# A change to a kernel

A Trainium2 kernel in Tile. Each change is traced through the code before it is run; then its result is given, and at the end why.

## The inputs

From the reference program:

~~~python
kernel_name = 'mk_macaron_d4_jaxref_r8_4f9ed2'
~~~

The reference program's inputs, by name, type and shape:

~~~text
L0_attn_x: float32 [4, 256, 256]
L0_attn_w_qkv: float32 [256, 768]
L0_attn_w_out: float32 [256, 256]
L0_attn_ln_scale: float32 [16]
L0_attn_ln_bias: float32 [16]
L0_ffn_lut: float32 [16]
L0_ffn_gate_idx: int32 [688, 256]
L0_ffn_up_idx: int32 [688, 256]
L0_ffn_down_idx: int32 [256, 688]
L1_attn_freqs: float32 [256, 32, 2]
L1_attn_wq_w: float32 [2048, 256]
L1_attn_wq_b: float32 [2048]
L1_attn_wkv_a_w: float32 [64, 256]
L1_attn_wkv_b_w: float32 [4096, 64]
L1_attn_norm_w: float32 [64]
L1_attn_out_w: float32 [256, 2048]
L1_attn_out_b: float32 [256]
L1_ffn_W_router: float32 [256, 8]
L1_ffn_We_gate: float32 [8, 256, 176]
L1_ffn_We_up: float32 [8, 256, 176]
L1_ffn_We_down: float32 [8, 176, 256]
L1_ffn_Ws_gate: float32 [256, 352]
L1_ffn_Ws_up: float32 [256, 352]
L1_ffn_Ws_down: float32 [352, 256]
L2_attn_Wq: float32 [256, 2048]
L2_attn_Wk: float32 [256, 2048]
L2_attn_Wv: float32 [256, 2048]
L2_attn_Wa: float32 [256, 16]
L2_attn_ba: float32 [16]
L2_attn_Wb: float32 [256, 16]
L2_attn_bb: float32 [16]
L2_attn_Wg: float32 [256, 2048]
L2_attn_Wo: float32 [2048, 256]
L2_attn_qcw: float32 [2048, 4]
L2_attn_qcb: float32 [2048]
L2_attn_kcw: float32 [2048, 4]
L2_attn_kcb: float32 [2048]
L2_attn_vcw: float32 [2048, 4]
L2_attn_vcb: float32 [2048]
L2_attn_ln_w: float32 [128]
L2_attn_ln_b: float32 [128]
L2_ffn_gate_w: float32 [64, 256]
L2_ffn_gate_up_proj: float32 [64, 256, 192]
L2_ffn_down_proj: float32 [64, 96, 256]
L2_ffn_shared_gate_w: float32 [192, 256]
L2_ffn_shared_up_w: float32 [192, 256]
L2_ffn_shared_down_w: float32 [256, 192]
L3_attn_wq: float32 [256, 256]
L3_attn_wk: float32 [256, 64]
L3_attn_wv: float32 [256, 64]
L3_attn_wo: float32 [256, 256]
L3_attn_wiq: float32 [256, 16]
L3_attn_wik: float32 [256, 16]
L3_attn_cwa: float32 [16]
L3_attn_cwb: float32 [16]
L3_ffn_w_up_q: int32 [1024, 256]
L3_ffn_w_up_scale: float32 [1024, 4]
L3_ffn_b_up: float32 [1024]
L3_ffn_w_up_lora_a: float32 [256, 16]
L3_ffn_w_up_lora_b: float32 [16, 1024]
L3_ffn_w_down_q: int32 [256, 1024]
L3_ffn_w_down_scale: float32 [256, 16]
L3_ffn_b_down: float32 [256]
L3_ffn_w_down_lora_a: float32 [1024, 16]
L3_ffn_w_down_lora_b: float32 [16, 256]
~~~

## The kernel

This version passes the check below. Parts that the changes do not touch are left out, as marked.

~~~python
from contextlib import ExitStack, contextmanager
from types import SimpleNamespace
import numpy as np
import concourse.bass as bass
import concourse.tile as tile
from concourse import mybir
F32 = mybir.dt.float32
I32 = mybir.dt.int32
U32 = mybir.dt.uint32
AF = mybir.ActivationFunctionType
ALU = mybir.AluOpType
AX = mybir.AxisListType
PSUM = bass.MemoryType.PSUM
DRAM = bass.MemoryType.DRAM
P = 128
B, S, D = 4, 256, 256
T = B * S
NT = T // P
KC = D // P
HALF = 512
SLOT = 4096
NEG = -1.0e30
def _constants():
    parts, at, n = [], {}, 0
# ... lines 25 to 27 left out
        at[name] = (n, n + a.shape[1])
# ... lines 29 to 35 left out
    put("iota", np.tile(np.arange(64.0), (P, 1)))
# ... lines 37 to 58 left out
    put("spread", (expert == p[:, None, None] % 32) & (tile_of < 11))
    return np.concatenate(parts, 1), at
CONSTS, CONST_AT = _constants()
class Maker:
    def __init__(self, tc, io, ctx):
        self.tc, self.nc, self.io = tc, tc.nc, io
        nc = self.nc
        pool = lambda name, bufs, **kw: ctx.enter_context(tc.tile_pool(name=name, bufs=bufs, **kw))
        self.const = pool("const", 1)
        self.resid = pool("resid", 1)
        self.turn = 0
        self.ident = self.table(self.const, "ident")
        self.eps5 = self.const.tile([P, 1], F32, name="eps5")
        nc.gpsimd.memset(self.eps5, 1e-5)
# ... lines 73 to 80 stand in the diff
        t = pool.tile([P, b - a], F32, name=f"t_{name}", bufs=1)
        self.nc.sync.dma_start(out=t, in_=self.io.consts[:, a:b])
        return t
    @contextmanager
    def banks(self, mm, tr, acc):
        assert mm + tr + acc <= 8
        with ExitStack() as ctx:
            pool = lambda name, bufs: ctx.enter_context(self.tc.tile_pool(name=name, bufs=bufs, space=PSUM))
            self.psum, self.pacc = pool("psum", mm) if mm else None, pool("pacc", acc)
            self.ptr = pool("ptr", tr) if tr else None
            yield
    def mm_bank(self):
        return self.psum.tile([P, 512], F32, name="mmb")
    def tr_bank(self):
        if self.ptr is None:
            return self.mm_bank()
        return self.ptr.tile([P, 512], F32, name="trb")
    def acc_bank(self):
        return self.pacc.tile([P, 512], F32, name="accb")
    def slot(self, n):
        assert n <= SLOT
        t = self.wts.tile([P, SLOT], F32, name="slot")
        return t[:, :n]
    def mm(self, out, pairs, **kw):
        last = len(pairs) - 1
        for i, (a, b) in enumerate(pairs):
            self.nc.tensor.matmul(out=out, lhsT=a, rhs=b, start=i == 0, stop=i == last, **kw)
    def tr(self, out, in_):
        n = in_.shape[0]
        self.nc.tensor.transpose(out, in_, self.ident[:n, :n])
    def copy(self, out, in_):
        self.turn ^= 1
        if self.turn:
            self.nc.vector.tensor_copy(out, in_)
        else:
            self.nc.scalar.copy(out, in_)
    def xk(self, k, t):
        return self.xT[t // 4][:, k, (t % 4) * P : (t % 4 + 1) * P]
    def row_bcast(self, pool, ap, n, name):
        t = pool.tile([P, n], F32, name=name)
        self.nc.sync.dma_start(out=t, in_=ap.partition_broadcast(P))
        return t
    def norm(self, keep=None):
        nc, tc = self.nc, self.tc
        with tc.tile_pool(name="norm", bufs=2) as wk:
            mv = wk.tile([P, NT, 2], F32, name="mv")
            for t in range(NT):
                st = wk.tile([P, 6], F32, name="st")
                nc.vector.bn_stats(st, self.x[t])
                nc.vector.bn_aggr(mv[:, t, :], st)
            sd = wk.tile([P, NT], F32, name="sd")
            nc.scalar.activation(sd, mv[:, :, 1], AF.Sqrt, bias=self.eps5)
            rs = wk.tile([P, NT], F32, name="rs")
            nc.vector.reciprocal(rs, sd)
            for t in range(NT):
                xn = keep[t] if keep is not None else wk.tile([P, D], F32, name="xn", bufs=3)
                nc.vector.tensor_scalar(xn, self.x[t], mv[:, t, 0:1], rs[:, t : t + 1], ALU.subtract, ALU.mult)
                tb = self.tr_bank()
                for k in range(KC):
                    self.tr(tb[:, k * P : (k + 1) * P], xn[:, k * P : (k + 1) * P])
                self.copy(
# ... lines 142 to 158 stand in the diff
    parts, live, turn, more = iter(parts), [], 0, True
    while more or live:
        if more and len(live) < width and (not live or turn >= apart):
            new = next(parts, None)
            more = new is not None
            if more:
                live.append(new)
                turn = 0
        turn += 1
        for g in list(live):
            if next(g, live) is live:
                live.remove(g)
        yield
# ... lines 172 to 180 stand in the diff
    s = m.slot(2 * 768 + 4 * 256 + 6 * 256)
    w.qkv = s[:, : 2 * 768].rearrange("p (k o) -> p k o", k=2)
    w.o = s[:, 2 * 768 : 2 * 768 + 1024].rearrange("p (g o) -> p g o", g=4)
    w.d = s[:, 2 * 768 + 1024 :].rearrange("p (f o) -> p f o", f=6)
# ... lines 185 to 241 stand in the diff
            h = m.gated(
# ... lines 243 to 254 stand in the diff
    m.norm()
    with ExitStack() as ctx:
        pool = lambda name, bufs, **kw: ctx.enter_context(m.tc.tile_pool(name=name, bufs=bufs, **kw))
        one, wk, pairs = pool("l0a1", 1), pool("l0a", 2), pool("l0s", 2, space=PSUM)
        cos, sin = (m.table(one, n).rearrange("p (i d) -> p i d", i=2) for n in ("cos_h", "sin_h"))
        heads = lambda a, n: a.unsqueeze(1).to_broadcast([P, 32, n])
        dims = lambda a: a.unsqueeze(2).to_broadcast([P, 32, 16])
        ones = one.tile([P, 32], F32, name="ones")
        nc.gpsimd.memset(ones, 1.0)
        pads = [one.tile([P, 32, 32], F32, name=f"pad{i}") for i in range(3)]
# ... lines 265 to 268 left out
        def tokens(b, i):
# ... lines 270 to 275 left out
            raw = wk.tile([P, 32, 16], F32, name="raw")
# ... lines 277 to 280 left out
            sw = wk.tile([P, 32, 16], F32, name="sw")
# ... lines 282 to 288 left out
            sq = wk.tile([P, 32, 16], F32, name="sw")
            nc.scalar.activation(sq, r, AF.Square)
            yield
            sd = wk.tile([P, 32], F32, name="sd")
# ... lines 293 to 314 left out
        def group(b, g):
            while count.started < 4 * b + g or b not in made or made[b][2] < 2:
                yield
            qT, kT, _ = made[b]
# ... lines 319 to 360 left out
        def parts():
# ... lines 362 to 367 left out
        staggered(parts(), width=8, apart=1)
def router(m, wk, wr, experts, keep):
# ... lines 370 to 373 left out
    wide = lambda a: a.unsqueeze(2).to_broadcast([P, NT, experts])
# ... lines 375 to 384 left out
    idx = wk.tile([P, NT, 8], U32, name="r_idx")
    for t in range(NT):
        nc.vector.max(val[:, t, :], e[:, t, :])
        nc.vector.max_index(idx[:, t, :], val[:, t, :], e[:, t, :])
    at = wk.tile([P, NT, keep], F32, name="r_at")
    nc.vector.tensor_copy(at, idx[:, :, :keep])
    return val, at
def l1_ffn_weights(m):
    nc, io = m.nc, m.io
    w = SimpleNamespace()
    a, b, c = (m.slot(4096) for _ in range(3))
# ... lines 396 to 401 stand in the diff
        nc.sync.dma_start(
            out=t[:, :, 1408:], in_=getattr(io, f"L1_ffn_Ws_{name}").rearrange("(k p) f -> p k f", p=P)
        )
    for name, t in (("gate", w.g), ("up", w.u)):
        for k in range(KC):
            nc.sync.dma_start(
                out=t[:, k, :1408].rearrange("p (e f) -> p e f", e=8),
                in_=getattr(io, f"L1_ffn_We_{name}").rearrange("e (k p) f -> k p e f", p=P)[k],
            )
    shared = io.L1_ffn_Ws_down
    nc.sync.dma_start(out=w.d[:, 11:13, :], in_=shared[:256].rearrange("(n p) d -> p n d", p=P))
    nc.sync.dma_start(out=w.d[:96, 13, :], in_=shared[256:])
    nc.sync.dma_start(out=w.d[:, :11, :], in_=io.L1_ffn_We_down.rearrange("e f d -> (e f) d").rearrange("(n p) d -> p n d", p=P))
    return w
def l1_ffn(m, w):
    nc = m.nc
# ... lines 418 to 425 stand in the diff
        def shares():
            val, at = router(m, wk, w.r, 8, 2)
            each = [one([P, NT, 8], f"share{i}") for i in range(2)]
            wide = lambda a, i: a[:, :, i : i + 1].to_broadcast([P, NT, 8])
            for i, e in enumerate(each):
                nc.vector.tensor_tensor(e, iota, wide(at, i), ALU.is_equal)
                nc.vector.tensor_tensor(e, e, wide(val, i), ALU.mult)
            four = lambda e: e.unsqueeze(2).to_broadcast([P, NT, 4, 8])
            nc.vector.tensor_tensor(comb4[:, :, :, :8], four(each[0]), four(each[1]), ALU.add)
# ... lines 435 to 440 left out
        def feature(half, f):
            n = 96 if f == 13 else P
            cols = slice(f * P, f * P + n)
# ... lines 444 to 447 left out
            sg = wk.tile([P, HALF], F32, name="sg", bufs=3)
# ... lines 449 to 456 left out
        def down(half, q, h):
            o = m.acc_bank()
            m.mm(o[:, :D], [(a[:, q * P : (q + 1) * P], w.d[: a.shape[0], f, :]) for f, a in sorted(h.items())])
            m.add_to_x(half * 4 + q, o[:, :D], 0.5)
# ... lines 461 to 475 left out
def l1_attn_weights(m, stage):
    nc, io = m.nc, m.io
# ... lines 478 to 485 left out
    scale = float(np.float32(1.0) / np.sqrt(np.float32(128)))
    one = lambda shape, name: stage.tile(shape, F32, name=name, bufs=1)
    fr, bq, len2 = one([16, 32, 2], "fr"), one([16, P], "bq"), one([16, P], "len2")
    a, cols = one([64, D], "a"), one([P, 2, 16], "cols")
# ... lines 490 to 495 left out
        rows = slice(512 * g, 512 * g + 512)
# ... lines 497 to 518 left out
        tb = m.tr_bank()
# ... lines 520 to 560 left out
def l1_attn(m, w):
    nc = m.nc
    m.norm()
    with ExitStack() as ctx:
        pool = lambda name, bufs, **kw: ctx.enter_context(m.tc.tile_pool(name=name, bufs=bufs, **kw))
        one, wk, scores = pool("l1a1", 1), pool("l1a", 3), pool("l1s", 2, space=PSUM)
# ... lines 567 to 572 left out
        raw, sq = one.tile([P, NT, 64], F32, name="raw"), one.tile([P, NT, 64], F32, name="sq")
        nc.vector.tensor_copy(raw, lp)
        nc.scalar.activation(sq, lp, AF.Square)
        sd = one.tile([P, NT], F32, name="sd")
        nc.vector.tensor_reduce(sd, sq, AX.X, ALU.add)
        nc.scalar.activation(sd, sd, AF.Sqrt, bias=m.eps6, scale=1.0 / 64)
# ... lines 579 to 585 left out
        for half in range(2):
# ... lines 587 to 591 left out
        def unit(b, p):
            half, at = b // 2, b % 2 * S
# ... lines 594 to 648 left out
        staggered((unit(b, p) for b in range(B) for p in range(8)), width=6, apart=1)
def l2_tables(m):
    nc = m.nc
    got = []
    with m.tc.tile_pool(name="zeros", bufs=1) as wk:
        zero = wk.tile([P, D + 64], F32, name="zero")
        nc.gpsimd.memset(zero, 0.0)
        for i in range(2):
            parts = m.dram.tile([T * 6 + P, D], F32, name=f"parts{i}")
            table = m.dram.tile([T + P, D + 64], F32, name=f"table{i}")
            nc.sync.dma_start(out=table[T:, :], in_=zero)
            for t in range(NT):
                nc.sync.dma_start(
                    out=parts[t * 6 * P : (t + 1) * 6 * P, :].rearrange("(p k) d -> p k d", k=6),
                    in_=zero[:, :D].unsqueeze(1).to_broadcast([P, 6, D]),
                )
            got.append((table, parts))
    return got
def l2_ffn_weights(m):
    nc, io = m.nc, m.io
    w = SimpleNamespace()
    w.r = m.small.tile([P, KC, 64], F32, name="l2_router")
    w.sg = m.small.tile([P, KC, 192], F32, name="l2_sg")
    w.su = m.small.tile([P, KC, 192], F32, name="l2_su")
    w.sd = m.small.tile([96, 2, D], F32, name="l2_sd")
    with m.tc.tile_pool(name="l2w", bufs=1) as wk:
        a = wk.tile([64, D], F32, name="a")
        nc.sync.dma_start(out=a, in_=io.L2_ffn_gate_w)
        tb = m.tr_bank()
# ... lines 678 to 680 left out
        for src, out in ((io.L2_ffn_shared_gate_w, w.sg), (io.L2_ffn_shared_up_w, w.su)):
# ... lines 682 to 684 left out
            for k in range(KC):
                for f in range(2):
                    m.tr(tb[:, k * 192 + f * 96 : k * 192 + f * 96 + 96], a[:, f, k * P : (k + 1) * P])
# ... lines 688 to 690 left out
        tb = m.tr_bank()
        for f in range(2):
            for c in range(2):
# ... lines 694 to 700 stand in the diff
    with ExitStack() as ctx:
        pool = lambda name, bufs, **kw: ctx.enter_context(m.tc.tile_pool(name=name, bufs=bufs, **kw))
        one = pool("l2f1", 1)
        slot = [one.tile([P, 32], I32, name=n) for n in ("source", "target")]
        with m.tc.tile_pool(name="l2r", bufs=1) as wk:
            tile_ = lambda shape, name: wk.tile(shape, F32, name=name)
            base, starts, number = (m.table(wk, n) for n in ("base", "starts", "number"))
            xs = tile_([P, NT, D + E], "xs")
            m.norm(keep=[xs[:, t, :D] for t in range(NT)])
# ... lines 710 to 753 left out
            nc.vector.tensor_scalar(q, v, 0.125, -0.4375, ALU.mult, ALU.add)
            nc.vector.tensor_scalar(q, q, 8388608.0, None, ALU.add)
            nc.vector.tensor_scalar(q, q, -8388608.0, None, ALU.add)
            nc.vector.tensor_scalar(s, q, -1.0, float(T), ALU.mult, ALU.add)
            nc.vector.tensor_copy(slot[0], s)
            nc.vector.scalar_tensor_tensor(f, q, -8.0, v, ALU.mult, ALU.add)
            nc.vector.scalar_tensor_tensor(f, s, float(K), f, ALU.mult, ALU.add)
            nc.vector.tensor_scalar(s, q, 0.0, number, ALU.is_equal, ALU.mult)
# ... lines 762 to 774 stand in the diff
        def experts(g):
            if g % 2 == 0:
                weights["gu"] = m.slot(3072).rearrange("p (e k i) -> p e k i", e=8, k=KC)
# ... lines 778 to 781 left out
            if g % 4 == 0:
                weights["down"] = m.slot(4096)[:96].rearrange("p (e d) -> p e d", e=16)
# ... lines 784 to 786 left out
            gu, down = weights["gu"], weights["down"]
            rows = []
            for i in range(2):
                r = wk.tile([P, D + E], F32, name="rows", bufs=10)
# ... lines 791 to 801 left out
            xT = wk.tile([P, 2, KC, P], F32, name="gx")
# ... lines 803 to 813 left out
            sg = wk.tile([P, 2, 96], F32, name="sg4")
# ... lines 815 to 831 left out
            for i in range(2):
                for j in range(2):
                    half = slice(64 * j, 64 * j + 64)
                    m.mm(op[half, i, :], [(hT[:, i, half], down[:, 4 * (g % 4) + 2 * i + j, :])])
            os = wk.tile([P, 2, D], F32, name="os", bufs=3)
            m.copy(os, op)
            for i in range(2):
                ins = nc.gpsimd.indirect_dma_start(
                    out=parts, out_offset=bass.IndirectOffsetOnAxis(ap=slot[1][:, 2 * g + i : 2 * g + i + 1], axis=0),
                    in_=os[:, i, :], in_offset=None,
                )
                m.tc.declare_no_dep(ins.ins, group=spread, reason="rows of different slots are different rows")
# ... lines 844 to 849 stand in the diff
                out=got.rearrange("p k d -> p (k d)"),
                in_=parts[t * K * P : (t + 1) * K * P, :].rearrange("(p k) d -> p (k d)", k=K),
            )
# ... lines 853 to 855 left out
            nc.vector.tensor_reduce(y, got.rearrange("p k d -> p d k"), AX.X, ALU.add)
            m.add_to_x(t, y, 0.5)
def l2_attn_weights(m):
    nc, io = m.nc, m.io
    w = SimpleNamespace()
    w.ab = m.small.tile([P, KC, 32], F32, name="l2_ab")
    w.ba = m.small.tile([16, 1], F32, name="l2_ba")
    for i, n in enumerate("ab"):
        nc.sync.dma_start(
            out=w.ab[:, :, 16 * i : 16 * i + 16], in_=getattr(io, f"L2_attn_W{n}").rearrange("(k p) h -> p k h", p=P)
        )
    nc.sync.dma_start(out=w.ba, in_=io.L2_attn_ba.unsqueeze(1))
    w.bb = m.row_bcast(m.small, io.L2_attn_bb, 16, "l2_bb")
    w.ln = m.small.tile([P, 2], F32, name="l2_ln")
    nc.sync.dma_start(out=w.ln[:, 0:1], in_=io.L2_attn_ln_w.unsqueeze(1))
    nc.sync.dma_start(out=w.ln[:, 1:2], in_=io.L2_attn_ln_b.unsqueeze(1))
    nc.vector.tensor_scalar(w.ln, w.ln, 0.5, None, ALU.mult)
    w.conv = m.small.tile([P, 3, 5, 16], F32, name="l2_conv")
    with m.tc.tile_pool(name="l2aw", bufs=1) as wk:
        tb = m.tr_bank()
        for i, n in enumerate("qkv"):
            taps = wk.tile([16, P, 4], F32, name=f"taps{i}")
            nc.sync.dma_start(out=taps, in_=getattr(io, f"L2_attn_{n}cw").rearrange("(h p) j -> h p j", h=16))
            bias = wk.tile([16, P], F32, name=f"bias{i}")
            nc.sync.dma_start(out=bias, in_=getattr(io, f"L2_attn_{n}cb").rearrange("(h p) -> h p", h=16))
            for j in range(5):
                at = (i * 5 + j) * 16
                m.tr(tb[:, at : at + 16], taps[:, :, j] if j < 4 else bias)
        m.copy(w.conv, tb[:, :240].rearrange("p (i j h) -> p i j h", i=3, j=5))
    return w
def l2_attn(m, w):
    nc, io = m.nc, m.io
    m.norm()
    C, G = P, 4
    AHEAD = 11
    ident = m.ident
    with ExitStack() as ctx:
        pool = lambda name, bufs, **kw: ctx.enter_context(m.tc.tile_pool(name=name, bufs=bufs, **kw))
        one = pool("l2a1", 1)
# ... lines 895 to 905 left out
        with m.tc.tile_pool(name="l2a0", bufs=1) as pre:
# ... lines 907 to 945 left out
        wk = pool("l2a", 2)
        rows = lambda q, n=32: slice(q * n, q * n + n)
        def block(a, n, odd):
# ... lines 949 to 1044 left out
        def head(h, half, wq, wv):
# ... lines 1046 to 1087 left out
            att = wk.tile([P, G, C], F32, name="att")
# ... lines 1089 to 1127 left out
            for b in range(2):
                at = slice((2 * b + 1) * C, (2 * b + 2) * C)
# ... lines 1130 to 1152 left out
        def finish(half, g, wg, wo):
            while done.get((half, g), 0) < 4:
                yield
            o, sd = outs[half, g], sums[half, g]
# ... lines 1157 to 1179 left out
        def ends(g):
            wg = wk.tile([P, KC, 512], F32, name="wg", bufs=1)
# ... lines 1182 to 1192 left out
        def all_heads(g):
# ... lines 1194 to 1196 left out
            def parts():
# ... lines 1198 to 1205 left out
        for _ in ahead(0):
            pass
        for g in range(4):
            live = [all_heads(g)] + ([ahead(g + 1)] if g < 3 else [])
            while live:
                for a in list(live):
                    if next(a, live) is live:
                        live.remove(a)
def l3_ffn_weights(m):
    nc, io = m.nc, m.io
    w = SimpleNamespace()
# ... lines 1217 to 1242 stand in the diff
            )
            nc.sync.dma_start(
                out=sc.rearrange("p (c g) -> p c g", c=rows),
                in_=getattr(io, f"L3_ffn_w_{name}_scale").rearrange("(c p) g -> p c g", p=P),
            )
            nc.vector.scalar_tensor_tensor(
# ... lines 1249 to 1295 stand in the diff
    s = m.slot(768 + 512)
    w.qkv = s[:, :768].rearrange("p (k f) -> p k f", k=KC)
    w.o = s[:, 768:].rearrange("p (k f) -> p k f", k=KC)
    for name, a, b in (("wq", 0, 256), ("wk", 256, 320), ("wv", 320, 384)):
        nc.sync.dma_start(out=w.qkv[:, :, a:b], in_=getattr(io, f"L3_attn_{name}").rearrange("(k p) f -> p k f", p=P))
    nc.sync.dma_start(out=w.o, in_=io.L3_attn_wo.rearrange("(k p) f -> p k f", p=P))
    w.c = m.small.tile([64, 2], F32, name="l3_c")
    for i, n in enumerate("ab"):
        for h in range(4):
            nc.sync.dma_start(out=w.c[16 * h : 16 * h + 16, i : i + 1], in_=getattr(io, f"L3_attn_cw{n}").unsqueeze(1))
    return w
def softmax(m, wk, e, src, scale, name):
    nc = m.nc
    p, g, n = src.shape
    wide = lambda a: a.unsqueeze(2).to_broadcast([p, g, n])
    st = wk.tile([p, g], F32, name=name + "_m")
# ... lines 1312 to 1317 stand in the diff
    nc.vector.tensor_tensor(e, e, wide(sm), ALU.mult)
# ... lines 1319 to 1325 stand in the diff
        cw = one.tile([64, 2, 4], F32, name="cw")
        for i in range(2):
            nc.vector.tensor_scalar(cw[:, i, :], diag[:64, :4, 0], w.c[:, i : i + 1], None, ALU.mult)
# ... lines 1329 to 1335 stand in the diff
            for i in range(2):
# ... lines 1337 to 1351 stand in the diff
                    m.tr(tb[:, g * P : (g + 1) * P], flat[:, g * P : (g + 1) * P])
# ... lines 1353 to 1381 stand in the diff
            for g in range(2):
                m.mm(
                    ps[:, 16 * g : 16 * g + 16],
                    [(kw[:, i, 2 * g : 2 * g + 2].rearrange("p a c d -> p (a c d)"), block[:, i, 0, :]) for i in range(2)],
                )
            m.mm(
                ps[:, 64:128],
                [(block[:, i].rearrange("p h s -> p (h s)"), vw[:, i].rearrange("p h d -> p (h d)")) for i in range(2)],
            )
            for g in range(2):
                nc.vector.tensor_tensor(
                    ck[:, g], ps[:, 16 * g : 16 * g + 16].unsqueeze(1).to_broadcast([P, 8, 16]), diag, ALU.mult
                )
                nc.vector.tensor_tensor(
                    cv[:, g],
# ... lines 1397 to 1402 stand in the diff
                for g in range(2):
                    m.mm(
                        ps[:, g * P : (g + 1) * P],
# ... lines 1406 to 1426 stand in the diff
        nc = m.nc
        slots = lambda: tc.tile_pool(name="wts", bufs=6)
        m.dram = ctx.enter_context(tc.tile_pool(name="dram", bufs=1, space=DRAM))
        with tc.tile_pool(name="small2", bufs=1) as small2:
            with slots() as m.wts:
# ... lines 1432 to 1467 stand in the diff
def build(inputs):
    import concourse.bacc as bacc
    nc = bacc.Bacc("TRN2", target_bir_lowering=False, num_devices=1)
    io, arrays = SimpleNamespace(), {}
    def give(name, a):
        arrays[f"in_{name}_dram"] = a
        return nc.dram_tensor(f"in_{name}_dram", a.shape, mybir.dt.from_np(a.dtype), kind="ExternalInput").ap()
# ... lines 1475 to 1482 left out
    io.consts = give("consts", CONSTS)
    out = nc.dram_tensor("out_0_dram", (B, S, D), F32, kind="ExternalOutput").ap()
    io.out = out.rearrange("b s d -> (b s) d")
# ... lines 1486 to 1493 left out
~~~

## The check

Each version is built for the chip and then run in the instruction-level simulator with its race detector on. The run must end, and the outputs must be finite and agree with the reference within bounds. A version can fail by a data race, a semaphore race, a deadlock, NaN or inf, wrong values, a read of memory that it has not written, or a refusal by the build. The simulator fills memory that was never written with NaN and refuses most reads of bytes that still belong to an earlier tile. Tile gives a tile its slot at its first write; tiles of one tag take their slots in the order in which the code first writes them, while other ready work may be reordered; a deadlock over slots is found when the kernel is built.

## Change 1, to the kernel above

~~~diff
--- before.py
+++ after.py
@@ -73,8 +73,6 @@
         self.eps6 = self.const.tile([P, 1], F32, name="eps6")
         nc.gpsimd.memset(self.eps6, 1e-6)
         self.x = [self.resid.tile([P, D], F32, name=f"x{t}") for t in range(NT)]
-        for t in range(NT):
-            nc.sync.dma_start(out=self.x[t], in_=io.x[t * P : (t + 1) * P, :])
         self.xT = [self.resid.tile([P, KC, HALF], F32, name=f"xT{h}") for h in range(2)]
     def table(self, pool, name):
         a, b = CONST_AT[name]
@@ -142,17 +140,19 @@
                     self.xT[t // 4][:, :, (t % 4) * P : (t % 4 + 1) * P],
                     tb[:, : KC * P].rearrange("p (k t) -> p k t", k=KC),
                 )
-    def gated(self, wk, half, wg, wu, sizes, name):
-        nc = self.nc
-        h = wk.tile([P, len(sizes), HALF], F32, name=name)
+    def gated(self, wk, half, wg, wu, sizes, name, between=iter(())):
+        nc, hs = self.nc, []
         for f, n in enumerate(sizes):
             g, u = self.mm_bank(), self.mm_bank()
             self.mm(g[:n], [(wg(k, f), self.xT[half][:, k, :]) for k in range(KC)])
             self.mm(u[:n], [(wu(k, f), self.xT[half][:, k, :]) for k in range(KC)])
             sg = wk.tile([P, HALF], F32, name="sg")
             nc.scalar.activation(sg[:n], g[:n], AF.Silu)
-            nc.vector.tensor_tensor(h[:n, f, :], sg[:n], u[:n], ALU.mult)
-        return h
+            h = wk.tile([P, HALF], F32, name=name, bufs=len(sizes) + 3)
+            nc.vector.tensor_tensor(h[:n], sg[:n], u[:n], ALU.mult)
+            hs.append(h)
+            next(between, None)
+        return hs
     def add_to_x(self, t, got, scale):
         self.nc.vector.scalar_tensor_tensor(self.x[t], got, scale, self.x[t], ALU.mult, ALU.add)
 def turns(parts, width, apart):
@@ -172,9 +172,23 @@
 def staggered(parts, width, apart):
     for _ in turns(parts, width, apart):
         pass
-def l0_weights(m):
+def l0_weights(m, wk, early):
     nc, io = m.nc, m.io
     w = SimpleNamespace()
+    lut = m.row_bcast(wk, io.L0_ffn_lut, 16, "lut")
+    idx = {}
+    for name in ("gate", "up"):
+        src = getattr(io, f"L0_ffn_{name}_idx")
+        t = idx[name] = early.tile([P, 6, 256], I32, name=f"idx_{name}")
+        nc.gpsimd.memset(t[:, 5, :], 0)
+        nc.sync.dma_start(out=t[:, :3, :], in_=src[:384, :].rearrange("(c p) d -> p c d", p=P))
+        nc.sync.dma_start(out=t[:, 3:5, :], in_=src[384:640, :].rearrange("(c p) d -> p c d", p=P))
+        nc.sync.dma_start(out=t[:48, 5, :], in_=src[640:, :])
+        if name == "gate":
+            for i in range(NT):
+                nc.sync.dma_start(out=m.x[i], in_=io.x[i * P : (i + 1) * P, :])
+    t = idx["down"] = wk.tile([P, 2, 688], I32, name="idx_down")
+    nc.sync.dma_start(out=t, in_=io.L0_ffn_down_idx.rearrange("(c p) d -> p c d", p=P))
     s = m.slot(2 * 688 * 2)
     w.g = s[:, : 2 * 688].rearrange("p (k o) -> p k o", k=2)
     w.u = s[:, 2 * 688 :].rearrange("p (k o) -> p k o", k=2)
@@ -185,57 +199,60 @@
     w.ln = m.const.tile([P, 2], F32, name="l0_ln")
     nc.gpsimd.memset(w.ln, 0.0)
     nc.gpsimd.memset(w.o, 0.0)
-    with m.tc.tile_pool(name="l0w", bufs=1) as wk:
-        lut = m.row_bcast(wk, io.L0_ffn_lut, 16, "lut")
-        idx = []
-        for name in ("gate", "up"):
-            src = getattr(io, f"L0_ffn_{name}_idx")
-            t = wk.tile([P, 6, 256], I32, name=f"idx_{name}")
-            nc.gpsimd.memset(t[:, 5, :], 0)
-            nc.sync.dma_start(out=t[:, :5, :], in_=src[:640, :].rearrange("(c p) d -> p c d", p=P))
-            nc.sync.dma_start(out=t[:48, 5, :], in_=src[640:, :])
-            idx.append(t.rearrange("p c d -> p (c d)"))
-        t = wk.tile([P, 2, 688], I32, name="idx_down")
-        nc.sync.dma_start(out=t, in_=io.L0_ffn_down_idx.rearrange("(c p) d -> p c d", p=P))
-        idx.append(t.rearrange("p c d -> p (c d)"))
-        nc.sync.dma_start(out=w.qkv, in_=io.L0_attn_w_qkv.rearrange("(k p) o -> p k o", p=P))
-        for j in range(4):
-            rows = slice(32 * j, 32 * j + 16)
-            nc.sync.dma_start(out=w.o[rows], in_=io.L0_attn_w_out.rearrange("(g j d) o -> j d g o", j=4, d=16)[j])
-            for i, name in enumerate(("scale", "bias")):
-                nc.sync.dma_start(out=w.ln[rows, i : i + 1], in_=getattr(io, f"L0_attn_ln_{name}").unsqueeze(1))
-        nat = []
-        for n, t in enumerate(idx):
-            width = t.shape[1]
-            a = wk.tile([P, width], F32, name=f"nat{n}")
-            for c in range(16):
-                if c == 0:
-                    nc.vector.tensor_scalar(a, t, 0.0, lut[:, 0:1], ALU.is_equal, ALU.mult)
-                    continue
-                e = wk.tile([P, 1536], F32, name="one", bufs=2)
-                nc.vector.tensor_scalar(e[:, :width], t, float(c), lut[:, c : c + 1], ALU.is_equal, ALU.mult)
-                nc.vector.tensor_tensor(a, a, e[:, :width], ALU.add)
-            nat.append(a)
-        for a, out in ((nat[0], w.g), (nat[1], w.u)):
-            a = a.rearrange("p (c d) -> p c d", c=6)
+    nc.sync.dma_start(out=w.qkv, in_=io.L0_attn_w_qkv.rearrange("(k p) o -> p k o", p=P))
+    for j in range(4):
+        rows = slice(32 * j, 32 * j + 16)
+        nc.sync.dma_start(out=w.o[rows], in_=io.L0_attn_w_out.rearrange("(g j d) o -> j d g o", j=4, d=16)[j])
+        for i, name in enumerate(("scale", "bias")):
+            nc.sync.dma_start(out=w.ln[rows, i : i + 1], in_=getattr(io, f"L0_attn_ln_{name}").unsqueeze(1))
+    step = wk.tile([P, 8], F32, name="step")
+    nc.vector.tensor_tensor(step, lut[:, 1::2], lut[:, ::2], ALU.subtract)
+    def decode(t):
+        n = t.shape[1]
+        bits = []
+        for i in range(4):
+            bit = wk.tile([P, 768], I32, name=f"bit{i}", bufs=2 if i == 0 else 1)
+            nc.vector.tensor_scalar(bit[:, :n], t, 1 << i, None, ALU.bitwise_and)
+            bits.append(bit[:, :n])
+        def choose(i, at):
+            if i == 0:
+                v = wk.tile([P, 768], F32, name="leaf", bufs=7)[:, :n]
+                nc.scalar.activation(
+                    v, bits[0], AF.Identity, bias=lut[:, 2 * at : 2 * at + 1], scale=step[:, at : at + 1]
+                )
+                return v
+            v, other = choose(i - 1, 2 * at), choose(i - 1, 2 * at + 1)
+            nc.vector.copy_predicated(v, bits[i], other)
+            return v
+        return choose(3, 0)
+    def rows_of(name, out):
+        for i in range(2):
+            a = decode(idx[name][:, 3 * i : 3 * i + 3, :].rearrange("p c d -> p (c d)")).rearrange("p (c d) -> p c d", c=3)
             for k in range(KC):
-                for c0, n in ((0, 4), (4, 2)):
-                    tb = m.tr_bank()
-                    for c in range(c0, c0 + n):
-                        r = P if c < 5 else 48
-                        m.tr(tb[:, (c - c0) * P : (c - c0) * P + r], a[:r, c, k * P : (k + 1) * P])
-                    cols = min(n * P, 688 - c0 * P)
-                    m.copy(out[:, k, c0 * P : c0 * P + cols], tb[:, :cols])
-        a = nat[2].rearrange("p (c d) -> p c d", c=2)
-        for f in range(6):
-            r = P if f < 5 else 48
-            tb = m.tr_bank()
-            for c in range(2):
-                m.tr(tb[:r, c * P : (c + 1) * P], a[:, c, f * P : f * P + r])
-            m.copy(w.d[:r, f, :], tb[:r, :256])
-    return w
-def l0_ffn(m, w):
+                tb = m.tr_bank()
+                for c in range(3):
+                    r = 48 if 3 * i + c == 5 else P
+                    m.tr(tb[:, c * P : c * P + r], a[:r, c, k * P : (k + 1) * P])
+                cols = min(3 * P, 688 - 3 * i * P)
+                m.copy(out[:, k, 3 * i * P : 3 * i * P + cols], tb[:, :cols])
+    def down():
+        for c in range(2):
+            a = decode(idx["down"][:, c, :])
+            yield
+            for f in range(0, 6, 3):
+                tb = m.tr_bank()
+                for j in range(3):
+                    r = 48 if f + j == 5 else P
+                    m.tr(tb[:r, j * P : (j + 1) * P], a[:, (f + j) * P : (f + j) * P + r])
+                m.copy(w.d[:, f : f + 3, c * P : (c + 1) * P], tb[:, : 3 * P].rearrange("p (j d) -> p j d", j=3))
+            yield
+    rows_of("gate", w.g)
     m.norm()
+    rows_of("up", w.u)
+    return w, down()
+def l0_ffn(m, w, between=None):
+    if between is None:
+        m.norm()
     sizes = [P] * 5 + [48]
     with m.tc.tile_pool(name="l0f", bufs=2) as wk:
         for half in range(2):
@@ -243,12 +260,14 @@
                 wk, half,
                 lambda k, f: w.g[:, k, f * P : f * P + sizes[f]],
                 lambda k, f: w.u[:, k, f * P : f * P + sizes[f]],
-                sizes, "h",
+                sizes, "h", between or iter(()),
             )
+            for _ in between or ():
+                pass
             for q in range(4):
                 t = half * 4 + q
                 o = m.acc_bank()
-                m.mm(o[:, :D], [(h[:n, f, q * P : (q + 1) * P], w.d[:n, f, :]) for f, n in enumerate(sizes)])
+                m.mm(o[:, :D], [(h[f][:n, q * P : (q + 1) * P], w.d[:n, f, :]) for f, n in enumerate(sizes)])
                 m.add_to_x(t, o[:, :D], 0.5)
 def l0_attn(m, w):
     nc, io = m.nc, m.io
@@ -396,6 +415,9 @@
     w.g = a[:, :3520].rearrange("p (k f) -> p k f", k=2)
     w.u = b[:, :3520].rearrange("p (k f) -> p k f", k=2)
     w.d = c[:, :3584].rearrange("p (n d) -> p n d", n=14)
+    w.spread, w.iota = c[:, 3584:3968], a[:, 3520:3584]
+    for t, name in ((w.spread, "spread"), (w.iota, "iota")):
+        nc.sync.dma_start(out=t, in_=io.consts[:, slice(*CONST_AT[name])])
     w.r = m.small.tile([P, KC, 8], F32, name="l1_router")
     nc.sync.dma_start(out=w.r, in_=io.L1_ffn_W_router.rearrange("(k p) e -> p k e", p=P))
     for name, t in (("gate", w.g), ("up", w.u)):
@@ -418,8 +440,8 @@
     m.norm()
     with m.tc.tile_pool(name="l1f", bufs=2) as wk:
         one = lambda shape, name: wk.tile(shape, F32, name=name, bufs=1)
-        iota = m.table(wk, "iota")[:, :8].unsqueeze(1).to_broadcast([P, NT, 8])
-        spread = m.table(wk, "spread").rearrange("p (n f) -> p n f", n=3)
+        iota = w.iota[:, :8].unsqueeze(1).to_broadcast([P, NT, 8])
+        spread = w.spread.rearrange("p (n f) -> p n f", n=3)
         comb4 = one([P, NT, 4, 32], "comb4")
         nc.gpsimd.memset(comb4, 0.0)
         shareT = one([P, T], "shareT")
@@ -694,7 +716,7 @@
                 m.tr(tb[:96, f * D + c * P : f * D + (c + 1) * P], a[:, c, f * 96 : f * 96 + 96])
         m.copy(w.sd, tb[:96, : 2 * D].rearrange("p (f d) -> p f d", f=2))
     return w
-def l2_ffn(m, w, tables):
+def l2_ffn(m, w, tables, tail=None):
     nc, io = m.nc, m.io
     E, K = 64, 6
     table, parts = tables
@@ -762,13 +784,6 @@
             nc.vector.tensor_tensor(f, f, s, ALU.add)
             nc.vector.tensor_copy(slot[1], f)
         wk = pool("l2f", 2)
-        for half in range(2):
-            cols = lambda f: slice(f * 96, f * 96 + 96)
-            h = m.gated(wk, half, lambda k, f: w.sg[:, k, cols(f)], lambda k, f: w.su[:, k, cols(f)], [96] * 2, "hs")
-            for q in range(4):
-                o = m.acc_bank()
-                m.mm(o[:, :D], [(h[:96, f, q * P : (q + 1) * P], w.sd[:, f, :]) for f in range(2)])
-                m.add_to_x(half * 4 + q, o[:, :D], 0.5)
         weights = {}
         written = mybir.DependencyInfo(mybir.DependencyClass.Sync, mybir.DependencyReason.DATA)
         spread, scattered = f"into_{parts.name}", []
@@ -844,6 +859,15 @@
                 m.tc.add_to_no_dep_group(spread, ins.ins)
                 scattered.append(ins.ins)
         staggered((experts(g) for g in range(16)), width=8, apart=1)
+        for half in range(2):
+            cols = lambda f: slice(f * 96, f * 96 + 96)
+            h = m.gated(wk, half, lambda k, f: w.sg[:, k, cols(f)], lambda k, f: w.su[:, k, cols(f)], [96] * 2, "hs")
+            for q in range(4):
+                o = m.acc_bank()
+                m.mm(o[:, :D], [(h[f][:96, q * P : (q + 1) * P], w.sd[:, f, :]) for f in range(2)])
+                m.add_to_x(half * 4 + q, o[:, :D], 0.5)
+        if tail is not None:
+            tail()
         for t in range(NT):
             got = wk.tile([P, K, D], F32, name="got", bufs=3)
             ins = nc.sync.dma_start(
@@ -1217,26 +1241,34 @@
     s = m.slot(4096)
     w.up = s[:, :2048].rearrange("p (k f) -> p k f", k=KC)
     w.down = s[:, 2048:].rearrange("p (f d) -> p f d", f=8)
-    w.ua = m.small.tile([P, KC, 16], F32, name="l3_ua")
-    w.ub = m.small.tile([16, 1024], F32, name="l3_ub")
-    w.da = m.small.tile([P, 8, 16], F32, name="l3_da")
-    w.db = m.small.tile([17, D], F32, name="l3_db")
     w.bu = m.small.tile([P, 8], F32, name="l3_bu")
-    nc.sync.dma_start(out=w.ua, in_=io.L3_ffn_w_up_lora_a.rearrange("(k p) r -> p k r", p=P))
-    nc.sync.dma_start(out=w.ub, in_=io.L3_ffn_w_up_lora_b)
-    nc.sync.dma_start(out=w.da, in_=io.L3_ffn_w_down_lora_a.rearrange("(f p) r -> p f r", p=P))
-    nc.sync.dma_start(out=w.db[:16], in_=io.L3_ffn_w_down_lora_b)
-    nc.sync.dma_start(out=w.db[16:17], in_=io.L3_ffn_b_down.unsqueeze(0))
+    w.bd = m.row_bcast(m.small, io.L3_ffn_b_down, D, "l3_bd")
+    nc.vector.tensor_scalar(w.bd, w.bd, 0.5, None, ALU.mult)
     with m.tc.tile_pool(name="l3w", bufs=1) as wk:
         bu = wk.tile([8, P], F32, name="bu")
+        ua, da = wk.tile([P, KC, 16], F32, name="ua"), wk.tile([P, 8, 16], F32, name="da")
+        ub, db = wk.tile([16, 1024], F32, name="ub"), wk.tile([16, D], F32, name="db")
         nc.sync.dma_start(out=bu, in_=io.L3_ffn_b_up.rearrange("(f p) -> f p", p=P))
+        nc.sync.dma_start(out=ua, in_=io.L3_ffn_w_up_lora_a.rearrange("(k p) r -> p k r", p=P))
+        nc.sync.dma_start(out=ub, in_=io.L3_ffn_w_up_lora_b)
+        nc.sync.dma_start(out=da, in_=io.L3_ffn_w_down_lora_a.rearrange("(f p) r -> p f r", p=P))
+        nc.sync.dma_start(out=db, in_=io.L3_ffn_w_down_lora_b)
         tb = m.tr_bank()
         m.tr(tb[:, :8], bu)
         m.copy(w.bu, tb[:, :8])
+        uaT, daT = wk.tile([16, KC * P], F32, name="uaT"), wk.tile([16, 8 * P], F32, name="daT")
+        for a, out, n in ((ua, uaT, 2), (da, daT, 8)):
+            for i in range(0, n, 4):
+                tb = m.tr_bank()
+                for j in range(i, min(i + 4, n)):
+                    m.tr(tb[:16, (j - i) * P : (j - i + 1) * P], a[:, j, :])
+                cols = min(n - i, 4) * P
+                m.copy(out[:, i * P : i * P + cols], tb[:16, :cols])
+        ints, floats = m.wts.tile([P, SLOT], I32, name="slot"), m.slot(4096)
         for name, rows, cols in (("up", 8, D), ("down", 2, 1024)):
-            q = wk.tile([P, rows * cols // 64, 64], I32, name=f"q_{name}")
+            at = slice(0, 2048) if name == "up" else slice(2048, 4096)
+            q, a = (t[:, at].rearrange("p (n i) -> p n i", i=64) for t in (ints, floats))
             sc = wk.tile([P, rows * cols // 64], F32, name=f"s_{name}")
-            a = wk.tile([P, rows * cols // 64, 64], F32, name=f"w_{name}")
             nc.sync.dma_start(
                 out=q.rearrange("p (c g) i -> p c (g i)", c=rows),
                 in_=getattr(io, f"L3_ffn_w_{name}_q").rearrange("(c p) d -> p c d", p=P),
@@ -1249,47 +1281,54 @@
                 a, q, -7.5, sc.unsqueeze(2).to_broadcast([P, rows * cols // 64, 64]), ALU.add, ALU.mult
             )
             a = a.rearrange("p (c g) i -> p c (g i)", c=rows)
+            def turned(out, factors, blocks):
+                nc.tensor.matmul(out=out, lhsT=factors[0], rhs=factors[1], start=True, stop=False)
+                for i, block in enumerate(blocks):
+                    nc.tensor.matmul(
+                        out=out[:, i * P : (i + 1) * P], lhsT=block, rhs=m.ident, start=False, stop=i == len(blocks) - 1
+                    )
             if name == "up":
                 for k in range(KC):
                     for g in range(2):
                         tb = m.tr_bank()
-                        for i in range(4):
-                            m.tr(tb[:, i * P : (i + 1) * P], a[:, 4 * g + i, k * P : (k + 1) * P])
+                        turned(
+                            tb, (uaT[:, k * P : (k + 1) * P], ub[:, g * 512 : (g + 1) * 512]),
+                            [a[:, 4 * g + i, k * P : (k + 1) * P] for i in range(4)],
+                        )
                         m.copy(w.up[:, k, g * 512 : (g + 1) * 512], tb)
             else:
                 for g in range(4):
                     tb = m.tr_bank()
-                    for i in range(4):
-                        f, c = 2 * g + i // 2, i % 2
-                        m.tr(tb[:, i * P : (i + 1) * P], a[:, c, f * P : (f + 1) * P])
+                    for f in (2 * g, 2 * g + 1):
+                        turned(
+                            tb[:, f % 2 * D : (f % 2 + 1) * D], (daT[:, f * P : (f + 1) * P], db),
+                            [a[:, c, f * P : (f + 1) * P] for c in range(2)],
+                        )
                     m.copy(w.down[:, 2 * g : 2 * g + 2, :], tb.rearrange("p (f d) -> p f d", f=2))
     return w
 def l3_ffn(m, w):
     nc = m.nc
     m.norm()
     with m.tc.tile_pool(name="l3f", bufs=2) as wk:
-        for half in range(2):
-            xh = m.xT[half]
-            ps = m.mm_bank()
-            m.mm(ps[:16], [(w.ua[:, k, :], xh[:, k, :]) for k in range(KC)])
-            low = wk.tile([16, HALF], F32, name="low")
-            m.copy(low, ps[:16])
+        for t in range(NT):
+            nc.gpsimd.tensor_tensor(m.x[t], m.x[t], w.bd, ALU.add)
+        def up(half):
             h = wk.tile([P, 8, HALF], F32, name="h")
             for f in range(8):
-                fs = slice(f * P, (f + 1) * P)
                 ps = m.mm_bank()
-                m.mm(ps, [(w.up[:, k, fs], xh[:, k, :]) for k in range(KC)] + [(w.ub[:, fs], low)])
-                nc.scalar.activation(h[:, f, :], ps, AF.Relu, bias=w.bu[:, f : f + 1])
-            ps = m.mm_bank()
-            m.mm(ps[:16], [(w.da[:, f, :], h[:, f, :]) for f in range(8)])
-            low2 = wk.tile([17, HALF], F32, name="low2")
-            nc.gpsimd.memset(low2, 1.0)
-            m.copy(low2[:16], ps[:16])
+                m.mm(ps, [(w.up[:, k, f * P : (f + 1) * P], m.xT[half][:, k, :]) for k in range(KC)])
+                if f % 2:
+                    nc.vector.tensor_scalar(h[:, f, :], ps, w.bu[:, f : f + 1], 0.0, ALU.add, ALU.max)
+                else:
+                    nc.scalar.activation(h[:, f, :], ps, AF.Relu, bias=w.bu[:, f : f + 1])
+            return h
+        def down(half, h):
             for q in range(4):
-                qs = slice(q * P, (q + 1) * P)
                 o = m.acc_bank()
-                m.mm(o[:, :D], [(h[:, f, qs], w.down[:, f, :]) for f in range(8)] + [(low2[:, qs], w.db)])
+                m.mm(o[:, :D], [(h[:, f, q * P : (q + 1) * P], w.down[:, f, :]) for f in range(8)])
                 m.add_to_x(half * 4 + q, o[:, :D], 0.5)
+        for half in range(2):
+            down(half, up(half))
 def l3_attn_weights(m):
     nc, io = m.nc, m.io
     w = SimpleNamespace()
@@ -1312,6 +1351,7 @@
     nc.vector.tensor_reduce(st, src, AX.X, ALU.max)
     nc.vector.tensor_tensor(e, src, wide(st), ALU.subtract)
     nc.scalar.activation(e, e, AF.Exp, scale=scale)
+    yield
     sm = wk.tile([p, g], F32, name=name + "_s")
     nc.vector.tensor_reduce(sm, e, AX.X, ALU.add)
     nc.vector.reciprocal(sm, sm)
@@ -1319,7 +1359,7 @@
 def l3_attn(m, w):
     nc = m.nc
     m.norm()
-    with m.tc.tile_pool(name="l3a1", bufs=1) as one, m.tc.tile_pool(name="l3a", bufs=2) as wk:
+    with m.tc.tile_pool(name="l3a1", bufs=1) as one, m.tc.tile_pool(name="l3a", bufs=4) as wk:
         cos, sin = (m.table(one, n).rearrange("p (i d r) -> p i d r", i=2, r=2) for n in ("cos_p", "sin_p"))
         block = m.table(one, "block").rearrange("p (i h s) -> p i h s", i=2, h=8)
         diag = m.table(one, "diag").rearrange("p (h s) -> p h s", h=8)
@@ -1329,7 +1369,7 @@
         both = one.tile([8, 4], F32, name="both")
         nc.vector.tensor_tensor(both, m.ident[:8, :4], m.ident[:8, 4:8], ALU.add)
         nc.vector.tensor_scalar(both, both, 0.5, None, ALU.mult)
-        for b in range(B):
+        def sequence(b):
             qT = wk.tile([P, 2, S], F32, name="qT")
             kT = wk.tile([64, S], F32, name="kT")
             rot, raws = [], []
@@ -1337,15 +1377,17 @@
                 t = 2 * b + i
                 ps = m.mm_bank()
                 m.mm(ps[:, :384], [(m.xk(k, t), w.qkv[:, k, :]) for k in range(KC)])
-                raw = wk.tile([P, 24, 8, 2], F32, name="raw", bufs=4)
+                raw = wk.tile([P, 24, 8, 2], F32, name="raw", bufs=8)
                 nc.scalar.copy(raw, ps[:, :384].rearrange("p (h d r) -> p h d r", h=24, r=2))
-                r = wk.tile([P, 20, 8, 2], F32, name="r", bufs=4)
+                r = wk.tile([P, 20, 8, 2], F32, name="r", bufs=8)
                 sw = wk.tile([P, 20, 8, 2], F32, name="sw")
                 for a in range(2):
                     wide = lambda x: x[:, i, :, a].unsqueeze(1).to_broadcast([P, 20, 8])
                     nc.vector.tensor_tensor(r[:, :, :, a], raw[:, :20, :, a], wide(cos), ALU.mult)
-                    nc.vector.tensor_tensor(sw[:, :, :, a], raw[:, :20, :, 1 - a], wide(sin), ALU.mult)
+                    nc.gpsimd.tensor_tensor(sw[:, :, :, a], raw[:, :20, :, 1 - a], wide(sin), ALU.mult)
+                yield
                 nc.vector.tensor_tensor(r, r, sw, ALU.add)
+                yield
                 flat = r.rearrange("p h d r -> p (h d r)")
                 tb = m.tr_bank()
                 for g in range(2):
@@ -1353,29 +1395,33 @@
                 m.tr(tb[:64, 256:384], flat[:, 256:])
                 m.copy(qT[:, :, i * P : (i + 1) * P], tb[:, :256].rearrange("p (g t) -> p g t", g=2))
                 m.copy(kT[:, i * P : (i + 1) * P], tb[:64, 256:384])
+                yield
                 raws.append(raw)
                 rot.append(r)
             ps = m.mm_bank()
             m.mm(ps[:8, :S], [(cw.rearrange("p i h -> p (i h)"), kT)])
             e = wk.tile([8, 16, 16], F32, name="e")
-            softmax(m, wk, e, ps[:8, :S].rearrange("p (n r) -> p n r", n=16), 1.0, "c")
+            yield from softmax(m, wk, e, ps[:8, :S].rearrange("p (n r) -> p n r", n=16), 1.0, "c")
+            yield
             ef = e.rearrange("p n r -> p (n r)")
             ps = m.mm_bank()
             for i in range(2):
                 m.mm(ps[:, 4 * i : 4 * i + 4], [(ef[:, i * P : (i + 1) * P], both)])
             wt = wk.tile([P, 2, 4], F32, name="wt")
             nc.vector.tensor_copy(wt, ps[:, :8].rearrange("p (i h) -> p i h", i=2))
+            yield
             kw = wk.tile([P, 2, 4, 4, 16], F32, name="kw")
             vw = wk.tile([P, 2, 4, 16], F32, name="vw")
             for i in range(2):
                 k_, v_ = (a.rearrange("p h d r -> p h (d r)") for a in (rot[i][:, 16:], raws[i][:, 20:]))
-                nc.vector.tensor_tensor(
+                nc.gpsimd.tensor_tensor(
                     vw[:, i], v_, wt[:, i, :].unsqueeze(2).to_broadcast([P, 4, 16]), ALU.mult
                 )
                 nc.vector.tensor_tensor(
                     kw[:, i], k_.unsqueeze(2).to_broadcast([P, 4, 4, 16]),
                     wt[:, i, :].unsqueeze(2).unsqueeze(3).to_broadcast([P, 4, 4, 16]), ALU.mult,
                 )
+            yield
             ck = wk.tile([P, 2, 8, 16], F32, name="ck")
             cv = wk.tile([P, 2, 2, 4, 16], F32, name="cv")
             ps = m.mm_bank()
@@ -1397,6 +1443,7 @@
                     ps[:, 64 + 32 * g : 96 + 32 * g].rearrange("p (a d) -> p a d", a=2).unsqueeze(2).to_broadcast([P, 2, 4, 16]),
                     diag.rearrange("p (a c) d -> p a c d", a=2), ALU.mult,
                 )
+            yield
             aT = wk.tile([P, 2, S], F32, name="aT")
             for i in range(2):
                 ps = m.mm_bank()
@@ -1406,21 +1453,25 @@
                         [(qT[:, g, i * P : (i + 1) * P], ck[:, g].rearrange("p h s -> p (h s)"))],
                     )
                 att = wk.tile([P, 16, 16], F32, name="att")
-                softmax(m, wk, att, ps[:, :S].rearrange("p (h s) -> p h s", h=16), 0.25, "a")
+                yield from softmax(m, wk, att, ps[:, :S].rearrange("p (h s) -> p h s", h=16), 0.25, "a")
+                yield
                 flat = att.rearrange("p h s -> p (h s)")
                 tb = m.tr_bank()
                 for g in range(2):
                     m.tr(tb[:, g * P : (g + 1) * P], flat[:, g * P : (g + 1) * P])
                 m.copy(aT[:, :, i * P : (i + 1) * P], tb[:, :256].rearrange("p (g t) -> p g t", g=2))
+            yield
             op = m.acc_bank()
             for g in range(2):
                 m.mm(op[:, g * S : (g + 1) * S], [(cv[:, g].rearrange("p a c d -> p (a c d)"), aT[:, g, :])])
             oT = wk.tile([P, 2, S], F32, name="oT")
             m.copy(oT, op.rearrange("p (g t) -> p g t", g=2))
+            yield
             for i in range(2):
                 ps = m.mm_bank()
                 m.mm(ps[:, :D], [(oT[:, g, i * P : (i + 1) * P], w.o[:, g, :]) for g in range(2)])
                 m.add_to_x(2 * b + i, ps[:, :D], 1.0)
+        staggered((sequence(b) for b in range(B)), width=4, apart=3)
 def program(tc, io):
     with ExitStack() as ctx:
         m = Maker(tc, io, ctx)
@@ -1432,36 +1483,38 @@
                 with tc.tile_pool(name="small1", bufs=1) as m.small:
                     with tc.tile_pool(name="l1w", bufs=2) as stage:
                         with m.banks(4, 2, 2):
-                            w0 = l0_weights(m)
-                            wa, parts = l1_attn_weights(m, stage)
-                            next(parts)
-                            l0_ffn(m, w0)
+                            with tc.tile_pool(name="l0w", bufs=1) as wk:
+                                with tc.tile_pool(name="l0i", bufs=1) as early:
+                                    w0, rest = l0_weights(m, wk, early)
+                                wa, parts = l1_attn_weights(m, stage)
+                                w1 = l1_ffn_weights(m)
+                                next(parts)
+                                l0_ffn(m, w0, rest)
                         with m.banks(0, 2, 2):
                             l0_attn(m, w0)
                         with m.banks(4, 2, 2):
                             next(parts), next(parts)
                             l0_ffn(m, w0)
                             next(parts), next(parts)
-                            w = l1_ffn_weights(m)
-                            tables = l2_tables(m)
-                            l1_ffn(m, w)
+                            m.small = small2
+                            w2, wb = l2_ffn_weights(m), l2_attn_weights(m)
+                            l1_ffn(m, w1)
                     with m.banks(0, 2, 2):
+                        tables = l2_tables(m)
                         l1_attn(m, wa)
                     with m.banks(4, 2, 2):
-                        l1_ffn(m, w)
-                m.small = small2
+                        l1_ffn(m, w1)
                 with m.banks(4, 2, 2):
-                    w, wa = l2_ffn_weights(m), l2_attn_weights(m)
-                    l2_ffn(m, w, tables[0])
+                    l2_ffn(m, w2, tables[0])
             with m.banks(6, 0, 2):
-                l2_attn(m, wa)
-            with m.banks(4, 2, 2), slots() as m.wts:
-                l2_ffn(m, w, tables[1])
-                with tc.tile_pool(name="small3", bufs=1) as m.small:
-                    w, wa = l3_ffn_weights(m), l3_attn_weights(m)
-                    l3_ffn(m, w)
-                    l3_attn(m, wa)
-                    l3_ffn(m, w)
+                l2_attn(m, wb)
+            with m.banks(4, 2, 2), tc.tile_pool(name="small3", bufs=1) as m.small, slots() as m.wts:
+                late = []
+                l2_ffn(m, w2, tables[1], lambda: late.extend((l3_ffn_weights(m), l3_attn_weights(m))))
+                w, wa = late
+                l3_ffn(m, w)
+                l3_attn(m, wa)
+                l3_ffn(m, w)
         for t in range(NT):
             nc.sync.dma_start(out=io.out[t * P : (t + 1) * P, :], in_=m.x[t])
 _SKIP = ("L3_attn_wiq", "L3_attn_wik")
~~~

### Trace

1. Hunks in order.
- Maker: the x loads leave `__init__`.
- `gated`: one `h` tile per f, `bufs=len(sizes)+3`, with `next(between)` after each f.
- `l0_weights`: gate and up idx tiles in pool `early`, x loads moved here, a bit-tree `decode` (tags bit0..3, leaf bufs 7), `rows_of`, and generator `down()` writing `w.d` through `tr_bank`.
- `l0_ffn`: `norm` skipped when `between` is given; `between` drained before the down matmuls.
- l1: `spread` and `iota` move into the tails of slots c and a.
- `l2_ffn`: the shared-expert block moves after the experts; `tail()` added.
- `l3_ffn_weights`: LoRA folded into the weights by `turned`, `w.bd` added, two more "slot" tiles (`ints`, `floats`).
- `l3_ffn`: GpSimd bias add, Relu alternating between engines.
- `softmax` and `l3_attn`: generators, bufs 4, two products on GpSimd, staggered with width 4.
- `program`: loads hoisted, pools reordered.

2. x is now loaded inside the `name == "gate"` branch. The first reader is `m.norm()` after `rows_of("gate", w.g)`, later in program order, so Tile tracks the dependency. The first `l0_ffn(m, w0, rest)` uses that norm's xT, and nothing alters x in between.

3. `decode` arithmetic. `bit0 = t & 1` is 0 or 1. The leaf is `bias + scale*bit0 = lut[2at] + (lut[2at+1]-lut[2at])*bit0`, correct up to one rounding. `choose(i, at)` overwrites v with `other` where `bits[i]` is nonzero, so bit 3 picks at=1, covering lut[8..15]. The mask values are 2, 4 and 8; the Trainium skill does not say which predicate values `copy_predicated` accepts. Leaf slots: at leaf 7 the live tiles are L0, L4, L6 and L7, plus the previous decode's result L0, which makes 5 of 7. No slot cycle forms.

4. `rows_of`. Every byte of `idx` is written: chunks 0..2 and 3..4 by DMA, chunk 5 by `memset(t[:, 5, :], 0)` followed by the 48-row DMA.
- i=0: three transposes fill tb columns 0..383; `cols = min(384, 688) = 384`.
- i=1: c=0,1 fill 0..255; c=2 has r=48 and writes `tb[:, 256:304]` on all 128 partitions; `cols = min(384, 688-384) = 304`.
The copy reads exactly what was written.

5. `down()`. Here r limits the output partitions, not the columns: `m.tr(tb[:r, j*P:(j+1)*P], a[:, (f+j)*P : (f+j)*P + r])`.
- c=0, f=0: j=0,1,2 all have r=128 and fill `tb[:, 0:384]`. The copy of `tb[:, :3*P]` reads written data.
- c=0, f=3: j=0,1 (f+j = 3, 4) are full. j=2 has f+j=5, r=48, input columns 640..687, and writes only `tb[:48, 256:384]`.
Does the copy respect that? The line is `m.copy(w.d[:, f : f + 3, c * P : (c + 1) * P], tb[:, : 3 * P].rearrange(...))`, over all 128 partitions. It reads `tb[48:128, 256:384]`, which this fresh `tb = m.tr_bank()` never wrote. The removed code copied `tb[:r, :256]` into `w.d[:r, f, :]` and had no such read.

6. What do those bytes hold? Pool `ptr` has 2 slots under `banks(4, 2, 2)`, one tag "trb". Earlier trb tiles wrote columns 256..383 on all partitions: `rows_of` at i=0 does so for k=0 and k=1, for gate and for up, and f=0 of `down()` does so just before. In whichever bank the f=3 tile lands, some of those bytes were last written under an earlier tile or were never written at all. The simulator refuses most reads of bytes that belong to an earlier tile. The garbage would land in `w.d[48:, 5, :]`, which the matmul `w.d[:n, f, :]` with n=48 never reads, so the values would be harmless; the read by the copy is itself the fault.

7. When is it reached? `gated` for half 0 calls `next(between)` after each f: after f=0 comes decode c=0, after f=1 the transposes and copies of c=0, including f=3. The bad read thus falls early in the first `l0_ffn`, and again for c=1 after f=3. It happens on every schedule.

8. Could the build fail first? The "slot" tag has 6 bufs. `l0_weights` takes 2 and `l1_ffn_weights` takes 3, now hoisted ahead of `l0_ffn`. The lines of `l1_attn_weights` that may take slots are left out. In the passing order all of these were traced before any later `m.slot`, with w0's two released after the second `l0_ffn`; now all five are live together, leaving one slot for `wa`. Whether `wa` needs more is not printed.

9. SBUF at the first `l0_ffn`, per partition:
- wts 96 KiB; resid 8 + 8 = 16 KiB.
- l0w: leaf 7×3 = 21, bits 5×3 = 15, idx_down 5.4, about 41.5 KiB.
- l0f: h 9×2 = 18, sg 2×2 = 4, 22 KiB. `early` (12 KiB) has closed by then.
- small2 holds l2 weights of about 7 KiB.
The sum is about 183 KiB before `small1`, `stage` and const, whose sizes are left out, so the total against roughly 208 KiB cannot be formed.

10. `gated` slots: six h tiles per half from 9 bufs. Half 1's fourth tile waits for half 0's down matmuls, which are traced earlier and depend on nothing in half 1. For "hs" there are 2 tiles from 5 bufs.

11. l1 tails: `c[:, 3584:3968]` lies past `w.d` (3584) and below 4096; 384 = 3×128 fits `n=3`. `a[:, 3520:3584]` is 64 wide, matching `np.arange(64.0)`. Both are DMA-written before use.

12. `turned`, down case: f=2g runs `start=True` on columns 0..255 and then accumulates two identity products. f=2g+1 then starts on columns 256..511. The Trainium skill, PSUM — Partial Sum Buffer, states that a first matmul clears the bank's bits but not its data, and that matmuls complete in program order. The first group is finished by then, so its sums survive. `uaT` (n=2, cols 256) and `daT` (two rounds of 512) copy `tb[:16]` only, as written.

13. Second slots pool: `s`, `ints`, `floats` and the l3_attn slot follow the experts' slots, which the already traced matmuls release. `w.bd` is added to x after `m.norm()` reads it, which gives the 0.5·bias residual. The GpSimd operands (x, bd, raw, sin, wt) are all in SBUF.

14. `l3_attn` staggering: each `mm_bank` ps is consumed before the next yield, including the softmax subtract that reads `src`. Four sequences fit bufs 4, and raw and r need 2×4 = 8, which matches `bufs=8`.

15. Weighing. The read in steps 5 to 7 is certain and comes early in the run: the copy in `down()` at f=3 takes 80 partitions × 128 columns of PSUM that its tile never wrote. A build refusal over space, the bitwise or predicated operands, or a slot deadlock from steps 8 and 9 would come earlier, but the printed lines establish none of them. The forecast is a refused read of memory that is unwritten or still holds another tile's data.

Verdict before the run: it reads memory that it has not written, or goes out of bounds (chance of passing: 6 in 100).

### Result

The version read memory that it had not written, or went out of bounds.

~~~text
RuntimeError: Attempt to read data for psum tensor trb_496 (id: 22) accessed memory that's potentially conflicting with
  - trb_347 (line 95, 
~~~

## Trying a fix

Step 5 found it. `trb_496` is likely the tile that `down()` copies whole at f=3, and part of its unwritten `tb[48:128, 256:384]` still belongs to `trb_347`. Line 95, counted with two lines removed, is the `trb` return in `tr_bank`. The message is cut there.

~~~diff
--- before.py
+++ after.py
@@ -245,5 +245,8 @@
                     r = 48 if f + j == 5 else P
                     m.tr(tb[:r, j * P : (j + 1) * P], a[:, (f + j) * P : (f + j) * P + r])
-                m.copy(w.d[:, f : f + 3, c * P : (c + 1) * P], tb[:, : 3 * P].rearrange("p (j d) -> p j d", j=3))
+                n = 3 if f == 0 else 2
+                m.copy(w.d[:, f : f + n, c * P : (c + 1) * P], tb[:, : n * P].rearrange("p (j d) -> p j d", j=n))
+                if n == 2:
+                    m.copy(w.d[:48, 5, c * P : (c + 1) * P], tb[:48, 2 * P : 3 * P])
             yield
     rows_of("gate", w.g)
~~~

The f=3 copies now read 256 full columns and 48 partitions of the last block, exactly what the transposes wrote. The down matmul reads only `w.d[:48, 5, :]`, so the rows left out are not needed. No tile is added, and two extra copies per call merely keep the engines alternating. The risk is a second fault later in the kernel, where the first run never arrived, such as in the staggered `l3_attn` or the folded weights. Chance of passing: 86 in 100.

The patched version passed the check.

The passing run confirms the cause: with only the copy in `down()` changed, the refused read is gone and no second fault shows. The patch makes the copies read no byte that the transposes left unwritten. The stale values were never used, so the patch changes no result and only meets the check. It gives up nothing of the change but one more copy for each c, and the code shows no other place to mend. The patched version was not run on a chip. Which copy read `trb_496` was only called likely.

## Why change 1 failed

The rule comes from the check: most reads of bytes that still belong to an earlier tile are refused, the copy's here among them, whether or not anything later uses what was read. The kernel before the change kept it by copying `tb[:r, :256]` into `w.d[:r, f, :]`, with the same r that bounded its transposes.

Only the checker objects (chip not run). The Trainium skill, PSUM — Partial Sum Buffer, says bytes that a matmul does not write keep old data that stays readable, and the stale values land in `w.d[48:, 5, :]`, which the matmul over `w.d[:n, f, :]` with n=48 skips.

The trace in hindsight. Step 5 decided it by setting the write `tb[:48, 256:384]` against the 128-partition copy; steps 6 and 7, which tied those bytes to earlier "trb" tiles and placed the read early in the run, hold too. Step 3's "one rounding" leaves out the rounding that the subtraction into `step` can add. Steps 8 and 9 rested on left-out lines (the slots of `l1_attn_weights`, the sizes of `small1`, `stage` and const), and step 3 left the mask values 2, 4 and 8 open. The failing version built, which settles space, slot deadlock and the build's acceptance of the operands. The patched version differs from it only in `down()` and passes, so the masks work in the simulator; on the chip they are not run. The trace named no second fault, and none showed.

To carry over. When several transposes are merged into one PSUM tile and evacuated by a single copy, compare the partitions and columns that the copy reads with those that each transpose writes. A short last block may limit the output partitions, as here, or the columns.
